# A change to a kernel

A Trainium2 kernel in Tile. Each change is traced through the code before it is run; then its result is given, and at the end why.

## The inputs

From the reference program:

~~~python
kernel_name = 'mk_prb_d2_jaxref_r8_b16a71'
~~~

The reference program's inputs, by name, type and shape:

~~~text
L0_attn_x: float32 [16, 256, 256]
L0_attn_w_qkv: float32 [768, 256]
L0_attn_w_swiglu: float32 [2048, 256]
L0_attn_w_out: float32 [256, 1024]
L0_ffn_gate_w: float32 [256, 32]
L0_ffn_e_bias: float32 [32]
L0_ffn_Wu: float32 [32, 256, 128]
L0_ffn_Wd: float32 [32, 128, 256]
L0_ffn_Wsu: float32 [256, 512]
L0_ffn_Wsd: float32 [512, 256]
L1_attn_Wq_w: float32 [256, 256]
L1_attn_Wq_b: float32 [256]
L1_attn_Wo_w: float32 [256, 256]
L1_attn_Wo_b: float32 [256]
L1_attn_rms_w: float32 [256]
L1_ffn_gate_w: float32 [8, 256]
L1_ffn_gate_b: float32 [8]
L1_ffn_w1: bfloat16 [8, 176, 256]
L1_ffn_w2: bfloat16 [8, 256, 176]
L1_ffn_w3: bfloat16 [8, 176, 256]
L1_ffn_sw1: bfloat16 [176, 256]
L1_ffn_sw2: bfloat16 [256, 176]
L1_ffn_sw3: bfloat16 [176, 256]
~~~

## The kernel

This version passes the check below. Parts that the changes do not touch are left out, as marked.

~~~python
from contextlib import ExitStack
import concourse.bass as bass
import concourse.tile as tile
from concourse import mybir
# ... lines 5 to 10 stand in the diff
AX = mybir.AxisListType
PSUM = bass.MemoryType.PSUM
P = 128
D = 256
KC = D // P
B, S = 16, 256
T = B * S
GT = 512
NG = T // GT
TT = GT // P
F0 = 1024
NF0 = F0 // P
E0, I0 = 32, 128
NGR, TOPG, TOPK0 = 4, 2, 4
SI = 512
NSI = SI // P
H, DK = 16, 16
# ... lines 28 to 39 stand in the diff
    r = np.arange(P)
    c[:, C_ID : C_ID + P] = np.eye(P)
    c[:, C_TRI : C_TRI + P] = r[:, None] <= r[None, :]
    c[:, C_ONE : C_ONE + P] = 1.0
    c[:, C_MASK + P : C_MASK + 2 * P] = np.where(r[None, :] <= r[:, None], 0.0, NEG)
    f = np.float32
    inv = f(1.0) / np.power(f(10000.0), np.arange(0, DK, 2, dtype=f) / f(DK))
    ang = np.arange(S, dtype=f)[:, None] * inv[None, :]
    cos, sin = np.cos(ang).astype(f), np.sin(ang).astype(f)
    both = np.concatenate([cos, cos], 1).reshape(2, P, DK)
    turn = np.concatenate([-sin, sin], 1).reshape(2, P, DK)
    c[:, C_COS : C_COS + 32] = both.transpose(1, 0, 2).reshape(P, 32)
    c[:, C_SIN : C_SIN + 32] = turn.transpose(1, 0, 2).reshape(P, 32)
    c[:, C_EO] = 0.25 * ((r // DK) % 2 == 0)
    c[:, C_EO + 1] = 0.25 * ((r // DK) % 2 == 1)
# ... lines 55 to 60 stand in the diff
@with_exitstack
# ... lines 62 to 68 stand in the diff
    nc = tc.nc
    xg = x.rearrange("(g t p) d -> g p t d", p=P, t=TT)
    og = out.rearrange("(g t p) d -> g p t d", p=P, t=TT)
    def kc_rows(ap):
        return ap.rearrange("(k p) n -> p k n", p=P)
    const = ctx.enter_context(tc.tile_pool(name="const", bufs=1))
    xpool = ctx.enter_context(tc.tile_pool(name="xres", bufs=1))
    wres = ctx.enter_context(tc.tile_pool(name="wres", bufs=1))
    cst = const.tile([P, C_END], F32, name="cst")
    nc.sync.dma_start(cst, consts)
    xs = [xpool.tile([P, TT, D], F32, tag=f"x{g}", name=f"x{g}") for g in range(NG)]
    nc.sync.dma_start(xs[0], xg[0])
    ident = cst[:, C_ID : C_ID + P]
    tri = cst[:, C_TRI : C_TRI + P]
    ones = cst[:, C_ONE : C_ONE + P]
    mask = cst[:, C_MASK : C_MASK + 2 * P]
    wqkvsu_t = wres.tile([P, KC, 3 * D + SI], F32, tag="wA", name="wqkvsu")
    nc.sync.dma_start(wqkvsu_t[:, :, : 3 * D], kc_rows(w_qkv))
    g0_t = const.tile([P, KC, E0], F32, name="g0")
    nc.sync.dma_start(g0_t, kc_rows(gate0))
    eb_t = const.tile([P, E0], F32, name="eb")
    nc.sync.dma_start(eb_t, e_bias.partition_broadcast(P))
    wsw_t = wres.tile([P, KC, 2 * F0], F32, tag="wB", name="wsw")
    nc.sync.dma_start(wsw_t, kc_rows(w_sw))
    nc.sync.dma_start(wqkvsu_t[:, :, 3 * D :], kc_rows(wsu))
# ... lines 94 to 99 stand in the diff
        yi = y.bitcast(I32)
        nc.vector.tensor_scalar(yi, v.bitcast(I32), 1, None, ALU.arith_shift_right)
        nc.vector.tensor_scalar(yi, yi, -1.0, float(0x5F3759DF), ALU.mult, ALU.add)
        for _ in range(4):
            nc.vector.tensor_tensor(t, y, y, ALU.mult)
# ... lines 105 to 111 stand in the diff
            nc.vector.bn_stats(st[:, t, :], xt[:, t, :])
            nc.vector.bn_aggr(mv[:, t, :], st[:, t, :])
        var = work.tile([P, TT], F32, tag="var", name="var")
        nc.vector.tensor_scalar(var, mv[:, :, 1], LN_EPS, None, ALU.add)
        rstd = rsqrt(work, var, TT, "ln")
# ... lines 117 to 123 stand in the diff
            junk = work.tile([P, D], F32, tag="junk", name="junk")
            nc.scalar.activation(junk, xn, AF.Square, accum_out=ssq[:, t : t + 1])
            nc.gpsimd.tensor_tensor(xt[:, t, :], xt[:, t, :], xn, ALU.add)
            xns.append(xn)
        for k in range(KC):
            tp = ps.tile([P, TT, P], F32, tag="a", name="tp")
            for t in range(TT):
                nc.tensor.transpose(tp[:, t, :], xns[t][:, k * P : (k + 1) * P], ident)
            flat = tp.rearrange("p t n -> p (t n)")
            if k % 2:
                nc.scalar.copy(xnT[:, k, :], flat)
            else:
                nc.vector.tensor_copy(xnT[:, k, :], flat)
        ms = work.tile([P, TT], F32, tag="ms", name="ms")
        nc.vector.tensor_scalar(ms, ssq, 1.0 / D, RMS_EPS, ALU.mult, ALU.add)
        return rsqrt(work, ms, TT, "rms")
# ... lines 140 to 165 stand in the diff
            sb = work.tile([P, GT], F32, tag="h", name="osb", bufs=4)
            if bias is not None:
                nc.scalar.activation(sb, oT[k], AF.Identity, bias=bias[:, k : k + 1])
            elif k % 2:
                nc.scalar.copy(sb, oT[k])
            else:
                nc.vector.tensor_copy(sb, oT[k])
            sbs.append(sb)
        for j in range(TT // 2):
            tp = ps.tile([P, 2, D], F32, tag="a", name="tpo")
            for t in range(2):
                for k in range(KC):
                    c = (2 * j + t) * P
                    nc.tensor.transpose(
                        tp[:, t, k * P : (k + 1) * P], sbs[k][:, c : c + P], ident
                    )
# ... lines 182 to 201 stand in the diff
                    lg[:, t, :], lambda k: xnT[:, k, t * P : (t + 1) * P], lambda k: g0_t[:, k, :]
                )
            sc = work.tile([P, TT, E0], F32, tag="sc", name="sc")
            nc.scalar.activation(sc, lg, AF.Exp, scale=-1.0)
            nc.vector.tensor_scalar(sc, sc, 1.0, None, ALU.add)
            nc.vector.reciprocal(sc, sc)
            sfc = work.tile([P, TT, E0], F32, tag="sfc", name="sfc", bufs=1)
            nc.vector.tensor_tensor(
                sfc, sc, eb_t.unsqueeze(1).to_broadcast([P, TT, E0]), ALU.add
            )
            g8 = work.tile([P, TT * NGR, 8], F32, tag="g8", name="g8", bufs=1)
            grp = sfc.rearrange("p t (g e) -> p (t g) e", g=NGR)
            for i in range(TT * NGR):
                nc.vector.max(g8[:, i, :], grp[:, i, :])
            gs = work.tile([P, TT, NGR], F32, tag="gs", name="gs", bufs=1)
            nc.vector.tensor_tensor(
                gs.rearrange("p t g -> p (t g)"), g8[:, :, 0], g8[:, :, 1], ALU.add
            )
            four = [P, TT, NGR, NGR]
            rival = gs.unsqueeze(2).to_broadcast(four)
            own = gs.unsqueeze(3).to_broadcast(four)
            ge = work.tile(four, F32, tag="ge", name="ge", bufs=1)
            gt = work.tile(four, F32, tag="gt", name="gt", bufs=1)
            nc.vector.tensor_tensor(ge, rival, own, ALU.is_ge)
            nc.vector.tensor_tensor(gt, rival, own, ALU.is_gt)
            lt = cst[:, C_LT : C_LT + 16].unsqueeze(1).to_broadcast([P, TT, 16])
            gef, gtf = (a.rearrange("p t i j -> p t (i j)") for a in (ge, gt))
            nc.vector.tensor_tensor(gef, gef, lt, ALU.mult)
            nc.vector.tensor_tensor(gtf, gtf, gef, ALU.max)
            rank = work.tile([P, TT * NGR], F32, tag="rank", name="rank", bufs=1)
            nc.vector.tensor_reduce(
                rank, gt.rearrange("p t i j -> p (t i) j"), AX.X, ALU.add
            )
            nc.vector.tensor_scalar(rank, rank, TOPG - 0.5, None, ALU.is_lt)
            nc.vector.tensor_tensor(
# ... lines 237 to 257 stand in the diff
                for j in range(2):
                    t = 2 * b + j
                    r = rs[:, t : t + 1]
                    lhs = lambda k, t=t: xnT[:, k, t * P : (t + 1) * P]
                    qk = ps.tile([P, 2, D], F32, tag="a", name="qk")
                    matmul_k(
                        qk.rearrange("p a d -> p (a d)"), lhs, lambda k: wqkvsu_t[:, k, : 2 * D]
                    )
                    v = ps.tile([P, D], F32, tag="d", name="v", bufs=2)
                    matmul_k(v, lhs, lambda k: wqkvsu_t[:, k, 2 * D : 3 * D])
                    ssq = work.tile([P, 2], F32, tag="ssq2", name="ssq2")
                    for a in range(2):
                        junk = work.tile([P, D], F32, tag="junk", name="junk2")
                        nc.scalar.activation(
                            junk, qk[:, a, :], AF.Square, scale=r, accum_out=ssq[:, a : a + 1]
                        )
                    ms = work.tile([P, 2], F32, tag="ms2", name="ms2")
                    nc.vector.tensor_scalar(ms, ssq, 1.0 / D, RMS_EPS, ALU.mult, ALU.add)
                    rr = rsqrt(work, ms, 2, "qk")
                    nq = work.tile([P, 1], F32, tag="nq", name="nq")
                    nk = work.tile([P, 1], F32, tag="nk", name="nk")
                    nc.vector.scalar_tensor_tensor(nq, rr[:, 0:1], -1.0, r, ALU.mult, ALU.mult)
                    nc.vector.tensor_tensor(nk, rr[:, 1:2], r, ALU.mult)
# ... lines 281 to 287 stand in the diff
                    )
                    wcs.append(wc.rearrange("p a d -> p (a d)"))
                    e1s.append(e1)
                ys = []
                for j in range(2):
                    cum = ps.tile([P, 2, D], F32, tag="a", name="cum")
                    cumf = cum.rearrange("p a d -> p (a d)")
                    for i in range(j + 1):
                        nc.tensor.matmul(
                            cumf,
                            lhsT=tri if i == j else ones,
                            rhs=wcs[i],
                            start=(i == 0),
                            stop=(i == j),
                        )
                    den = work.tile([P, D], F32, tag="den", name="den", bufs=1)
                    nc.vector.scalar_tensor_tensor(
                        den, cum[:, 1, :], 1e-6, e1s[j], ALU.add, ALU.mult
                    )
                    nc.vector.reciprocal(den, den)
                    y = work.tile([P, D], F32, tag="y", name="y")
                    nc.vector.tensor_tensor(y, cum[:, 0, :], den, ALU.mult)
                    ys.append(y)
                tp = ps.tile([P, KC, S], F32, tag="a", name="tpy")
                for j in range(2):
                    for k in range(KC):
                        nc.tensor.transpose(
# ... lines 315 to 322 stand in the diff
                for k in range(KC):
                    nc.tensor.matmul(
                        oT[k],
                        lhsT=wdn_t[:, c, k * P : (k + 1) * P],
                        rhs=h,
                        start=(c == 0),
                        stop=(c == NF0 + NSI - 1),
                    )
            for f in range(NF0):
                u = ps.tile([P, GT], F32, tag="a", name="u")
                gg = ps.tile([P, GT], F32, tag="a", name="gg")
                matmul_k(
                    gg,
                    lambda k: wsw_t[:, k, F0 + f * P : F0 + (f + 1) * P],
                    lambda k: yT[:, k, :],
                )
                matmul_k(u, lambda k: wsw_t[:, k, f * P : (f + 1) * P], lambda k: yT[:, k, :])
                sg = work.tile([P, GT], F32, tag="s", name="sg", bufs=2)
                nc.scalar.activation(sg, gg, AF.Silu)
                h = work.tile([P, GT], F32, tag="h", name="h", bufs=4)
                nc.vector.tensor_tensor(h, sg, u, ALU.mult)
                down(f, h)
            for f in range(NSI):
                u = ps.tile([P, GT], F32, tag="a", name="su")
                c = 3 * D + f * P
                matmul_k(u, lambda k: wqkvsu_t[:, k, c : c + P], lambda k: xnT[:, k, :])
                down(NF0 + f, relu2(u))
            add_back(work, ps, oT, xs[g], xs[g])
        def relu2(u):
            r = work.tile([P, GT], F32, tag="s", name="r", bufs=2)
            nc.scalar.activation(r, u, AF.Relu)
# ... lines 354 to 388 stand in the diff
    nc.gpsimd.dma_start(w3_t, kc_rows(w3))
    w2_t = wres.tile([P, NF1, D], F32, tag="wA", name="w2")
    full = (NF1 - 1) * P
    nc.gpsimd.dma_start(w2_t[:, : NF1 - 1, :], kc_rows(w2[:full, :]))
    nc.gpsimd.dma_start(w2_t[: F1 - full, NF1 - 1, :], w2[full:, :])
    wq_t = const.tile([P, KC, D], F32, name="wq")
    nc.sync.dma_start(wq_t, kc_rows(wq))
    wo_t = const.tile([P, KC, D], F32, name="wo")
    nc.sync.dma_start(wo_t, kc_rows(wo))
    bq_t = const.tile([P, D], F32, name="bq")
    nc.sync.dma_start(bq_t, bq.partition_broadcast(P))
    bo_t = const.tile([P, KC], F32, name="bo")
    nc.sync.dma_start(bo_t, bo)
    rw_t = const.tile([P, KC], F32, name="rw")
    nc.sync.dma_start(rw_t, rms_w)
    g1_t = const.tile([P, KC, E1], F32, name="g1")
    nc.sync.dma_start(g1_t, kc_rows(gate1))
    gb_t = const.tile([P, E1], F32, name="gb")
    nc.sync.dma_start(gb_t, gate_b.partition_broadcast(P))
    es_t = const.tile([E1 + 1, NF1 * P], F32, name="es")
    nc.sync.dma_start(es_t, esel)
    for k in range(KC):
        nc.vector.tensor_scalar(
            wq_t[:, k, :], wq_t[:, k, :], rw_t[:, k : k + 1], None, ALU.mult
        )
    with ExitStack() as l1:
        work = l1.enter_context(tc.tile_pool(name="work1", bufs=2))
        ps = l1.enter_context(tc.tile_pool(name="ps1", bufs=3, space=PSUM))
        def route1(xnT):
            lg = ps.tile([P, TT, E1], F32, tag="a", name="lg1")
            for t in range(TT):
                matmul_k(
                    lg[:, t, :], lambda k: xnT[:, k, t * P : (t + 1) * P], lambda k: g1_t[:, k, :]
                )
            n = [P, TT, E1]
            def small(tag):
                return work.tile(n, F32, tag=tag, name=tag)
            e, u, d, l, q = (small(f"sp{i}") for i in range(5))
            nc.scalar.activation(e, lg, AF.Abs)
            nc.scalar.activation(e, e, AF.Exp, scale=-1.0)
            nc.vector.tensor_scalar(u, e, 1.0, None, ALU.add)
            nc.vector.tensor_scalar(d, u, -1.0, None, ALU.add)
            nc.vector.tensor_scalar(q, d, 0.0, None, ALU.is_equal)
            nc.scalar.activation(l, u, AF.Ln)
            nc.vector.tensor_tensor(l, l, q, ALU.add)
            nc.vector.tensor_tensor(d, d, q, ALU.add)
            nc.vector.reciprocal(d, d)
            nc.vector.tensor_tensor(l, l, d, ALU.mult)
            nc.vector.tensor_tensor(l, l, e, ALU.mult)
            sp = small("sp")
            nc.vector.scalar_tensor_tensor(sp, lg, 0.0, l, ALU.max, ALU.add)
            pos = small("pos")
            nc.vector.tensor_scalar(pos, sp, 1e-37, None, ALU.max)
            y = rsqrt(work, pos.rearrange("p t e -> p (t e)"), TT * E1, "sq")
# ... lines 443 to 449 stand in the diff
            tp = ps.tile([E1 + 1, GT], F32, tag="a", name="tpc")
            for t in range(TT):
                nc.tensor.matmul(
                    tp[:, t * P : (t + 1) * P], lhsT=cw[:, t, :], rhs=ident, start=True, stop=True
                )
            cwT = work.tile([E1 + 1, GT], F32, tag="cwT", name="cwT")
            nc.vector.tensor_copy(cwT, tp)
            return cwT
        def attend(b, xnT, rs, oT):
            qv = work.tile([P, 2, D], F32, tag="qv", name="qv")
            qr = work.tile([P, 2, D], F32, tag="qr", name="qr")
            tmp = work.tile([P, 2, D], F32, tag="tmp", name="tmp")
            pq = ps.tile([P, 2, D], F32, tag="a", name="pq")
            for j in range(2):
                t = 2 * b + j
                matmul_k(
                    pq[:, j, :], lambda k: xnT[:, k, t * P : (t + 1) * P], lambda k: wq_t[:, k, :]
                )
                nc.vector.scalar_tensor_tensor(
                    qv[:, j, :], pq[:, j, :], rs[:, t : t + 1], bq_t, ALU.mult, ALU.add
                )
                v3, r3, t3 = (a[:, j, :].rearrange("p (h d) -> p h d", d=DK) for a in (qv, qr, tmp))
                hd = DK // 2
                cos = cst[:, C_COS + j * DK : C_COS + (j + 1) * DK].unsqueeze(1)
                sin = cst[:, C_SIN + j * DK : C_SIN + (j + 1) * DK].unsqueeze(1)
                nc.gpsimd.tensor_tensor(r3, v3, cos.to_broadcast([P, H, DK]), ALU.mult)
                half = [P, H, hd]
                nc.gpsimd.tensor_tensor(
                    t3[:, :, :hd], v3[:, :, hd:], sin[:, :, :hd].to_broadcast(half), ALU.mult
                )
                nc.gpsimd.tensor_tensor(
                    t3[:, :, hd:], v3[:, :, :hd], sin[:, :, hd:].to_broadcast(half), ALU.mult
                )
                nc.gpsimd.tensor_tensor(r3, r3, t3, ALU.add)
            tp = ps.tile([P, KC, S], F32, tag="a", name="tpq")
            for j in range(2):
                for c in range(KC):
                    nc.tensor.transpose(
                        tp[:, c, j * P : (j + 1) * P], qr[:, j, c * P : (c + 1) * P], ident
                    )
            kT = work.tile([P, KC, S], F32, tag="kT", name="kT")
            nc.scalar.copy(kT, tp)
            qT = []
            for par in range(2):
                a = work.tile([P, KC, S], F32, tag=f"qT{par}", name=f"qT{par}")
                nc.vector.tensor_scalar(
                    a, tp, cst[:, C_EO + par : C_EO + par + 1], None, ALU.mult
                )
                qT.append(a)
            sums = work.tile([P, 2, H], F32, tag="sums", name="sums")
            po = ps.tile([P, 2, D], F32, tag="d", name="po", bufs=1)
            def scores(i, r, heads, dst):
                n = (i + 1) * P
                nh = len(heads)
                sp = ps.tile([P, nh, n], F32, tag="a", name="sp")
                rows = slice(32 * r, 32 * r + 32)
                for s, (c, par) in enumerate(heads):
                    nc.tensor.matmul(
                        sp[:, s, :],
                        lhsT=qT[par][rows, c, i * P : (i + 1) * P],
                        rhs=kT[rows, c, :n],
# ... lines 511 to 513 left out
                m = mask[:, 2 * P - n :].unsqueeze(1).to_broadcast([P, nh, n])
                nc.vector.tensor_tensor(dst, sp, m, ALU.add)
                nm = work.tile([P, 4], F32, tag="nm", name="nm", bufs=4)
                nc.vector.tensor_reduce(nm[:, :nh], dst, AX.X, ALU.max, negate=True)
# ... lines 518 to 526 left out
            def flip(src, which):
                tp = ps.tile([P, 4, P], F32, tag="a", name="tpp")
                for s in range(4):
                    nc.tensor.transpose(tp[:, s, :], src[:, s, :], ident)
                sb = work.tile([P, 4, P], F32, tag="pT", name="pT", bufs=4)
                if which:
                    nc.scalar.copy(sb, tp)
                else:
                    nc.vector.tensor_copy(sb, tp)
                return sb
            for r in range(4):
                heads = [(c, par) for c in range(KC) for par in range(2)]
                s0 = work.tile([P, 4, P], F32, tag="sc", name="s0", bufs=4)
# ... lines 540 to 550 left out
                for c in range(KC):
                    s1 = work.tile([P, 2, S], F32, tag="sc", name="s1", bufs=4)
# ... lines 553 to 566 left out
            nc.vector.tensor_tensor(
                o.rearrange("p a (h d) -> p (a h) d", d=DK),
                po.rearrange("p a (h d) -> p (a h) d", d=DK),
                sums.rearrange("p a h -> p (a h)").unsqueeze(2).to_broadcast([P, 2 * H, DK]),
                ALU.mult,
            )
            tp = ps.tile([P, KC, S], F32, tag="a", name="tpo2")
            for j in range(2):
                for c in range(KC):
                    nc.tensor.transpose(
                        tp[:, c, j * P : (j + 1) * P], o[:, j, c * P : (c + 1) * P], ident
                    )
            nc.scalar.copy(oT[:, :, b * S : (b + 1) * S], tp)
        def mix1(g):
            xnT = work.tile([P, KC, GT], F32, tag="xnT", name="xnT1")
            rs = norms(work, ps, xs[g], xnT)
            cwT = route1(xnT)
            aT = work.tile([P, KC, GT], F32, tag="aT", name="aT")
            for b in range(GT // S):
                attend(b, xnT, rs, aT)
            return xnT, cwT, aT
        def experts1(g, xnT, cwT, aT):
            oT = [ps.tile([P, GT], F32, tag=f"o{k}", name=f"p{k}", bufs=1) for k in range(KC)]
            for c in range(NF1):
                n = min(P, F1 - c * P)
                h1 = ps.tile([P, GT], F32, tag="f", name="h1", bufs=2)
                h3 = ps.tile([P, GT], F32, tag="f", name="h3", bufs=2)
                matmul_k(
                    h1[:n], lambda k: w1_t[:, k, c * P : c * P + n], lambda k: xnT[:, k, :]
                )
                matmul_k(
                    h3[:n], lambda k: w3_t[:, k, c * P : c * P + n], lambda k: xnT[:, k, :]
                )
                cb = ps.tile([P, GT], F32, tag="f", name="cb", bufs=2)
# ... lines 601 to 603 left out
                s = work.tile([P, GT], F32, tag="s", name="s1", bufs=3)
                nc.scalar.activation(s[:n], h1[:n], AF.Silu)
                h = work.tile([P, GT], F32, tag="h", name="h1s", bufs=4)
                nc.vector.tensor_tensor(h[:n], s[:n], h3[:n], ALU.mult)
                nc.vector.tensor_tensor(h[:n], h[:n], cb[:n], ALU.mult)
# ... lines 609 to 611 left out
                        lhsT=w2_t[:n, c, k * P : (k + 1) * P],
                        rhs=h[:n],
                        start=(c == 0),
                        stop=False,
                    )
            for k in range(KC):
                for c in range(KC):
                    nc.tensor.matmul(
                        oT[k],
                        lhsT=wo_t[:, c, k * P : (k + 1) * P],
                        rhs=aT[:, c, :],
                        start=False,
                        stop=(c == KC - 1),
                    )
            res = work.tile([P, TT, D], F32, tag="res", name="res")
            add_back(work, ps, oT, xs[g], res, bias=bo_t)
            nc.sync.dma_start(og[g], res)
        nxt = mix1(0)
        for g in range(NG):
            cur = nxt
            if g + 1 < NG:
                nxt = mix1(g + 1)
            experts1(g, *cur)
def kernel(**inputs):
    import concourse.bacc as bacc
    import numpy as np
    from concourse.bass_utils import run_bass_kernel_spmd
    a = {k: np.asarray(v) for k, v in inputs.items()}
    c, sel = constants()
    w2 = np.concatenate(
        [a["L1_ffn_w2"].transpose(0, 2, 1).reshape(E1 * I1, D), a["L1_ffn_sw2"].T], 0
    )
    def up(w, sw):
        return np.concatenate([a[w].reshape(E1 * I1, D), a[sw]], 0).T
    arrays = {
        "x": a["L0_attn_x"].reshape(T, D),
        "w_qkv": a["L0_attn_w_qkv"].T,
        "w_sw": a["L0_attn_w_swiglu"].T,
# ... lines 650 to 657 stand in the diff
        "bq": a["L1_attn_Wq_b"],
        "wo": a["L1_attn_Wo_w"].T,
        "bo": a["L1_attn_Wo_b"].reshape(KC, P).T,
        "rms_w": a["L1_attn_rms_w"].reshape(KC, P).T,
        "gate1": a["L1_ffn_gate_w"].T,
        "gate_b": a["L1_ffn_gate_b"],
        "w1": up("L1_ffn_w1", "L1_ffn_sw1"),
        "w2": w2,
        "w3": up("L1_ffn_w3", "L1_ffn_sw3"),
        "consts": c,
        "esel": sel,
    }
    nc = bacc.Bacc("TRN2", target_bir_lowering=False, num_devices=1)
    sent, args = {}, []
    for name, v in arrays.items():
        v = np.ascontiguousarray(v)
        sent[f"in_{name}"] = v
        args.append(
            nc.dram_tensor(f"in_{name}", v.shape, mybir.dt.from_np(v.dtype), kind="ExternalInput").ap()
        )
    args.append(nc.dram_tensor("out", (T, D), F32, kind="ExternalOutput").ap())
    with tile.TileContext(nc) as tc:
        two_layers(tc, *args)
    r = run_bass_kernel_spmd(nc, [sent], core_ids=[0])
    return r.results[0]["out"].reshape(B, S, D)
~~~

## The check

Each version is built for the chip and then run in the instruction-level simulator with its race detector on. The run must end, and the outputs must be finite and agree with the reference within bounds. A version can fail by a data race, a semaphore race, a deadlock, NaN or inf, wrong values, a read of memory that it has not written, or a refusal by the build. The simulator fills memory that was never written with NaN and refuses most reads of bytes that still belong to an earlier tile. Tile gives a tile its slot at its first write; tiles of one tag take their slots in the order in which the code first writes them, while other ready work may be reordered; a deadlock over slots is found when the kernel is built.

## Change 1, to the kernel above

~~~diff
--- before.py
+++ after.py
@@ -5,6 +5,7 @@
 from concourse._compat import with_exitstack
 F32 = mybir.dt.float32
 I32 = mybir.dt.int32
+BF16 = mybir.dt.bfloat16
 U32 = mybir.dt.uint32
 AF = mybir.ActivationFunctionType
 ALU = mybir.AluOpType
@@ -28,12 +29,16 @@
 E1, I1, TOPK1 = 8, 176, 2
 F1 = (E1 + 1) * I1
 NF1 = -(-F1 // P)
+ET = 256
+ES = ET // P
+MT = (T * TOPK0 + E0 * (ET - 1)) // ET
 LN_EPS = 1e-5
 RMS_EPS = 1.1920929e-07
 NEG = -1e30
 C_ID, C_TRI, C_ONE, C_MASK = 0, 128, 256, 384
 C_COS, C_SIN, C_EO, C_LT, C_IOTA = 640, 672, 704, 706, 722
-C_END = 754
+C_ROW = 754
+C_END = 755
 def constants():
     import numpy as np
     c = np.zeros((P, C_END), np.float32)
@@ -55,6 +60,7 @@
     i = np.arange(NGR)
     c[:, C_LT : C_LT + 16] = (i[None, :] < i[:, None]).reshape(1, 16)
     c[:, C_IOTA : C_IOTA + 32] = np.arange(32)
+    c[:, C_ROW] = r
     sel = np.zeros((E1 + 1, NF1 * P), np.float32)
     sel[np.arange(F1) // I1, np.arange(F1)] = 1.0
     return c, sel
@@ -62,7 +68,7 @@
 def two_layers(
     ctx: ExitStack,
     tc: tile.TileContext,
-    x, w_qkv, w_sw, w_out, gate0, e_bias, wu, wd, wsu, wsd,
+    x, w_qkv, w_sw, w_out, gate0, e_bias, wud, wsu, wsd,
     wq, bq, wo, bo, rms_w, gate1, gate_b, w1, w2, w3,
     consts, esel, out,
 ):
@@ -94,6 +100,10 @@
     wdn_t = wres.tile([P, NF0 + NSI, D], F32, tag="wC", name="wdn")
     nc.sync.dma_start(wdn_t[:, :NF0, :], kc_rows(w_out))
     nc.sync.dma_start(wdn_t[:, NF0:, :], kc_rows(wsd))
+    tri_b = const.tile([P, P], BF16, name="tri_b")
+    nc.vector.tensor_copy(tri_b, tri)
+    ones_b = const.tile([P, P], BF16, name="ones_b")
+    nc.vector.tensor_copy(ones_b, ones)
     def rsqrt(pool, v, n, tag):
         y = pool.tile([P, n], F32, tag=f"{tag}y", name=f"{tag}y")
         t = pool.tile([P, n], F32, tag=f"{tag}t", name=f"{tag}t")
@@ -105,7 +115,7 @@
             nc.vector.scalar_tensor_tensor(t, t, -0.5, v, ALU.mult, ALU.mult)
             nc.vector.scalar_tensor_tensor(y, t, 1.5, y, ALU.add, ALU.mult)
         return y
-    def norms(work, ps, xt, xnT):
+    def norms(work, ps, xt, xnT, keep=None):
         st = work.tile([P, TT, 6], F32, tag="st", name="st")
         mv = work.tile([P, TT, 2], F32, tag="mv", name="mv")
         for t in range(TT):
@@ -117,7 +127,7 @@
         ssq = work.tile([P, TT], F32, tag="ssq", name="ssq")
         xns = []
         for t in range(TT):
-            xn = work.tile([P, D], F32, tag="xn", name="xn")
+            xn = keep[:, t, :] if keep is not None else work.tile([P, D], F32, tag="xn", name="xn")
             nc.vector.tensor_scalar(
                 xn, xt[:, t, :], mv[:, t, 0:1], rstd[:, t : t + 1], ALU.subtract, ALU.mult
             )
@@ -140,26 +150,30 @@
     def matmul_k(ps_ap, lhs, rhs):
         for k in range(KC):
             nc.tensor.matmul(ps_ap, lhsT=lhs(k), rhs=rhs(k), start=(k == 0), stop=(k == KC - 1))
-    def chosen(work, key, n, k, tag):
+    def one_hot(work, fi, n, k, tag):
+        oh = work.tile([P, TT * k, n], F32, tag=f"{tag}oh", name=f"{tag}oh", bufs=1)
+        nc.vector.tensor_tensor(
+            oh,
+            cst[:, C_IOTA : C_IOTA + n].unsqueeze(1).to_broadcast([P, TT * k, n]),
+            fi.unsqueeze(2).to_broadcast([P, TT * k, n]),
+            ALU.is_equal,
+        )
+        return oh
+    def chosen(work, key, n, k, tag, fi=None):
         m8 = work.tile([P, TT, 8], F32, tag=f"{tag}m8", name=f"{tag}m8")
         i8 = work.tile([P, TT, 8], U32, tag=f"{tag}i8", name=f"{tag}i8")
         for t in range(TT):
             nc.vector.max(m8[:, t, :], key[:, t, :])
             nc.vector.max_index(i8[:, t, :], m8[:, t, :], key[:, t, :])
-        fi = work.tile([P, TT, k], F32, tag=f"{tag}fi", name=f"{tag}fi")
-        nc.vector.tensor_copy(fi, i8[:, :, :k])
-        oh = work.tile([P, TT * k, n], F32, tag=f"{tag}oh", name=f"{tag}oh")
-        nc.vector.tensor_tensor(
-            oh,
-            cst[:, C_IOTA : C_IOTA + n].unsqueeze(1).to_broadcast([P, TT * k, n]),
-            fi.rearrange("p t k -> p (t k)").unsqueeze(2).to_broadcast([P, TT * k, n]),
-            ALU.is_equal,
-        )
+        if fi is None:
+            fi = work.tile([P, TT * k], F32, tag=f"{tag}fi", name=f"{tag}fi")
+        nc.vector.tensor_copy(fi.rearrange("p (t k) -> p t k", k=k), i8[:, :, :k])
+        oh = one_hot(work, fi, n, k, tag)
         sel = work.tile([P, TT, n], F32, tag=f"{tag}sel", name=f"{tag}sel")
         nc.vector.tensor_reduce(
             sel, oh.rearrange("p (t k) n -> p t n k", k=k), AX.X, ALU.add
         )
-        return sel
+        return sel, oh
     def add_back(work, ps, oT, xt, dst, bias=None):
         sbs = []
         for k in range(KC):
@@ -182,20 +196,27 @@
             s = slice(2 * j, 2 * j + 2)
             nc.vector.tensor_tensor(dst[:, s, :], xt[:, s, :], tp, ALU.add)
     with ExitStack() as l0:
-        wmoe = l0.enter_context(tc.tile_pool(name="wmoe", bufs=1))
+        keep = l0.enter_context(tc.tile_pool(name="keep", bufs=1))
         work = l0.enter_context(tc.tile_pool(name="work0", bufs=2))
         ps = l0.enter_context(tc.tile_pool(name="ps0", bufs=4, space=PSUM))
-        wu_t = wmoe.tile([P, KC, E0 * I0], F32, name="wu")
-        wd_t = wmoe.tile([P, E0, D], F32, name="wd")
-        wur, wdr = kc_rows(wu), wd.rearrange("p (e d) -> p e d", d=D)
-        for q in range(4):
-            c = slice(q * E0 * I0 // 4, (q + 1) * E0 * I0 // 4)
-            nc.sync.dma_start(wu_t[:, :, c], wur[:, :, c])
-            e = slice(q * E0 // 4, (q + 1) * E0 // 4)
-            nc.sync.dma_start(wd_t[:, e, :], wdr[:, e, :])
+        dram = l0.enter_context(tc.tile_pool(name="dram", bufs=1, space=bass.MemoryType.DRAM))
         for g in range(1, NG):
             nc.sync.dma_start(xs[g], xg[g])
-        def route0(xnT):
+        xns = [keep.tile([P, TT, D], F32, tag=f"xn{g}", name=f"xn{g}") for g in range(NG)]
+        xnTs = {}
+        firsts = keep.tile([P, NG * TT * TOPK0], F32, name="firsts")
+        ranks = keep.tile([P, NG * TT, E0], F32, name="ranks")
+        wks = keep.tile([P, NG * TT * TOPK0], F32, name="wks")
+        slots = keep.tile([P, NG * TT * TOPK0], U32, name="slots")
+        count = keep.tile([P, E0], BF16, name="count")
+        nc.vector.memset(count, 0.0)
+        eid = keep.tile([1, P], I32, name="eid")
+        x_sorted = dram.tile([MT * ET, D], F32, name="x_sorted")
+        y_sorted = dram.tile([MT * ET, D], F32, name="y_sorted")
+        xsr = x_sorted.rearrange("(m s p) d -> m p s d", p=P, s=ES)
+        ysr = y_sorted.rearrange("(m s p) d -> m p s d", p=P, s=ES)
+        wudr = wud.rearrange("(e p) n -> e p n", p=P)
+        def route0(g, xnT):
             lg = ps.tile([P, TT, E0], F32, tag="a", name="lg")
             for t in range(TT):
                 matmul_k(
@@ -237,21 +258,106 @@
                 grp, grp, rank.unsqueeze(2).to_broadcast([P, TT * NGR, 8]), ALU.mult
             )
             nc.vector.tensor_scalar(sfc, sfc, 0.0, None, ALU.add)
-            sel = chosen(work, sfc, E0, TOPK0, "r0")
-            nc.vector.tensor_tensor(sel, sel, sc, ALU.mult)
+            n = TT * TOPK0
+            sel, oh = chosen(work, sfc, E0, TOPK0, "r0", firsts[:, g * n : (g + 1) * n])
+            oh4 = oh.rearrange("p (t k) n -> p t k n", k=TOPK0)
+            nc.vector.tensor_tensor(
+                oh4,
+                oh4,
+                sc.unsqueeze(2).to_broadcast([P, TT, TOPK0, E0]),
+                ALU.mult,
+            )
+            wk = wks[:, g * n : (g + 1) * n]
+            nc.vector.tensor_reduce(wk, oh, AX.X, ALU.add)
+            wk3 = wk.rearrange("p (t k) -> p t k", k=TOPK0)
             ws = work.tile([P, TT], F32, tag="ws", name="ws")
-            nc.vector.tensor_reduce(ws, sel, AX.X, ALU.add)
+            nc.vector.tensor_reduce(ws, wk3, AX.X, ALU.add)
             nc.vector.tensor_scalar(ws, ws, 1e-20, None, ALU.add)
             nc.vector.reciprocal(ws, ws)
-            comb = work.tile([P, TT, E0], F32, tag="comb", name="comb")
+            nc.vector.tensor_scalar(ws, ws, 2.5, None, ALU.mult)
+            nc.vector.tensor_tensor(
+                wk3, wk3, ws.unsqueeze(2).to_broadcast([P, TT, TOPK0]), ALU.mult
+            )
+            selb = work.tile([P, TT, E0], BF16, tag="selb", name="selb")
+            nc.vector.tensor_copy(selb, sel)
+            rk = ps.tile([P, TT, E0], F32, tag="a", name="rk")
             for t in range(TT):
-                nc.vector.tensor_scalar(
-                    comb[:, t, :], sel[:, t, :], ws[:, t : t + 1], 2.5, ALU.mult, ALU.mult
-                )
-            return comb
-        def mix0(g):
-            xnT = work.tile([P, KC, GT], F32, tag="xnT", name="xnT")
-            rs = norms(work, ps, xs[g], xnT)
+                nc.tensor.matmul(rk[:, t, :], lhsT=tri_b, rhs=selb[:, t, :], start=True, stop=False)
+                nc.tensor.matmul(rk[:, t, :], lhsT=ones_b, rhs=count, start=False, stop=True)
+                nc.vector.tensor_tensor(count, count, selb[:, t, :], ALU.add)
+            nc.scalar.copy(ranks[:, g * TT : (g + 1) * TT, :], rk)
+        def place():
+            tot = ps.tile([P, E0], F32, tag="a", name="tot")
+            nc.tensor.matmul(tot, lhsT=ones_b, rhs=count, start=True, stop=True)
+            ni = work.tile([P, E0], I32, tag="ni", name="ni")
+            nc.vector.tensor_scalar(ni, tot, float(ET - 1), None, ALU.add)
+            nc.vector.tensor_scalar(ni, ni, ET.bit_length() - 1, None, ALU.arith_shift_right)
+            tiles = work.tile([P, E0], F32, tag="tiles", name="tiles", bufs=1)
+            nc.vector.tensor_copy(tiles, ni)
+            end = tiles
+            step = 1
+            while step < E0:
+                nxt = work.tile([P, E0], F32, tag="end", name="end")
+                nc.vector.tensor_copy(nxt[:, :step], end[:, :step])
+                nc.vector.tensor_tensor(
+                    nxt[:, step:], end[:, step:], end[:, : E0 - step], ALU.add
+                )
+                end = nxt
+                step *= 2
+            base = work.tile([P, E0], F32, tag="base", name="base", bufs=1)
+            nc.vector.tensor_tensor(base, end, tiles, ALU.subtract)
+            nc.vector.tensor_scalar(base, base, float(ET), -1.0, ALU.mult, ALU.add)
+            past = work.tile([P, E0], F32, tag="past", name="past", bufs=1)
+            nc.vector.tensor_scalar(
+                past, end, cst[:, C_ROW : C_ROW + 1], None, ALU.is_le
+            )
+            ecol = work.tile([P, 1], F32, tag="ecol", name="ecol", bufs=1)
+            nc.vector.tensor_reduce(ecol, past, AX.X, ALU.add)
+            nc.vector.tensor_scalar(ecol, ecol, float(E0 - 1), None, ALU.min)
+            erow = ps.tile([1, P], F32, tag="a", name="erow")
+            nc.tensor.matmul(erow, lhsT=ecol, rhs=ident, start=True, stop=True)
+            nc.vector.tensor_copy(eid, erow)
+            n = TT * TOPK0
+            for g in range(NG):
+                oh = one_hot(work, firsts[:, g * n : (g + 1) * n], E0, TOPK0, "r0")
+                at = work.tile([P, TT, E0], F32, tag="at", name="at")
+                nc.vector.tensor_tensor(
+                    at,
+                    ranks[:, g * TT : (g + 1) * TT, :],
+                    base.unsqueeze(1).to_broadcast([P, TT, E0]),
+                    ALU.add,
+                )
+                oh4 = oh.rearrange("p (t k) n -> p t k n", k=TOPK0)
+                nc.vector.tensor_tensor(
+                    oh4,
+                    oh4,
+                    at.unsqueeze(2).to_broadcast([P, TT, TOPK0, E0]),
+                    ALU.mult,
+                )
+                row = work.tile([P, TT * TOPK0], F32, tag="row", name="row")
+                nc.vector.tensor_reduce(row, oh, AX.X, ALU.add)
+                nc.vector.tensor_copy(slots[:, g * n : (g + 1) * n], row)
+                for t in range(TT):
+                    for k in range(TOPK0):
+                        c = g * n + t * TOPK0 + k
+                        ins = nc.gpsimd.indirect_dma_start(
+                            out=x_sorted,
+                            out_offset=bass.IndirectOffsetOnAxis(ap=slots[:, c : c + 1], axis=0),
+                            in_=xns[g][:, t, :],
+                            in_offset=None,
+                        ).ins
+                        if scattered:
+                            tc.declare_no_dep(ins, group="rows", reason="rows are distinct")
+                        tc.add_to_no_dep_group("rows", ins)
+                        scattered.append(ins)
+        scattered, loads = [], []
+        def prep0(g):
+            xnTs[g] = keep.tile([P, KC, GT], F32, tag="xnT", name="xnT", bufs=5)
+            rs = norms(work, ps, xs[g], xnTs[g], keep=xns[g])
+            route0(g, xnTs[g])
+            return rs
+        def mix0(g, rs):
+            xnT = xnTs[g]
             yT = work.tile([P, KC, GT], F32, tag="yT", name="yT", bufs=1)
             for b in range(GT // S):
                 wcs, e1s = [], []
@@ -281,7 +387,7 @@
                     e1 = work.tile([P, D], F32, tag="e1", name="e1")
                     nc.scalar.activation(e1, qk[:, 0, :], AF.Exp, scale=nq)
                     nc.gpsimd.tensor_scalar(e1, e1, 1.0, None, ALU.add)
-                    wc = work.tile([P, 2, D], F32, tag="wc", name="wc", bufs=3)
+                    wc = work.tile([P, 2, D], F32, tag="wc", name="wc", bufs=2)
                     nc.scalar.activation(wc[:, 1, :], qk[:, 1, :], AF.Exp, scale=nk)
                     nc.vector.scalar_tensor_tensor(
                         wc[:, 0, :], v, r, wc[:, 1, :], ALU.mult, ALU.mult
@@ -315,8 +421,7 @@
                             tp[:, k, j * P : (j + 1) * P], ys[j][:, k * P : (k + 1) * P], ident
                         )
                 nc.scalar.copy(yT[:, :, b * S : (b + 1) * S], tp)
-            comb = route0(xnT)
-            return xnT, yT, comb
+            return yT
         def dense0(g, xnT, yT):
             oT = [ps.tile([P, GT], F32, tag=f"o{k}", name=f"o{k}", bufs=1) for k in range(KC)]
             def down(c, h):
@@ -354,35 +459,80 @@
             a = work.tile([P, GT], F32, tag="h", name="a", bufs=4)
             nc.scalar.activation(a, r, AF.Square)
             return a
-        def experts0(g, xnT, comb):
-            for e in range(E0):
-                u = ps.tile([P, GT], F32, tag="a", name="eu")
-                matmul_k(
-                    u, lambda k: wu_t[:, k, e * I0 : (e + 1) * I0], lambda k: xnT[:, k, :]
-                )
-                a = relu2(u)
-                for j in range(TT // 2):
-                    o = ps.tile([P, 2, D], F32, tag="d", name="ed", bufs=2)
-                    for i in range(2):
-                        t = 2 * j + i
-                        nc.tensor.matmul(
-                            o[:, i, :],
-                            lhsT=a[:, t * P : (t + 1) * P],
-                            rhs=wd_t[:, e, :],
-                            start=True,
-                            stop=True,
-                        )
-                        xt = xs[g][:, t, :]
-                        nc.vector.scalar_tensor_tensor(
-                            xt, o[:, i, :], comb[:, t, e : e + 1], xt, ALU.mult, ALU.add
-                        )
-        nxt = mix0(0)
+        def expert_tile(m):
+            xr = work.tile([P, ES, D], F32, tag="xr", name="xr", bufs=2)
+            load = nc.sync.dma_start(xr, xsr[m]).ins
+            for ins in scattered if m == 0 else []:
+                tc.add_manual_dep(
+                    load,
+                    ins.name,
+                    mybir.DependencyInfo(mybir.DependencyClass.Sync, mybir.DependencyReason.DATA),
+                    reason="the rows have landed",
+                )
+            w = work.tile([P, 2 * I0 + D], F32, tag="w", name="w", bufs=2)
+            with tc.issue_after(loads[-1] if loads else load):
+                v = nc.sync.value_load(eid[0:1, m : m + 1], min_val=0, max_val=E0 - 1)
+            loads.append(nc.sync.dma_start(w, wudr[v]).ins)
+            tp = ps.tile([P, KC, ET], F32, tag="a", name="tpx")
+            for k in range(KC):
+                for i in range(ES):
+                    nc.tensor.transpose(
+                        tp[:, k, i * P : (i + 1) * P], xr[:, i, k * P : (k + 1) * P], ident
+                    )
+            xT = work.tile([P, KC, ET], F32, tag="xT", name="xT")
+            nc.vector.tensor_copy(xT, tp)
+            u = ps.tile([P, ET], F32, tag="d", name="eu", bufs=2)
+            matmul_k(u, lambda k: w[:, k * I0 : (k + 1) * I0], lambda k: xT[:, k, :])
+            r = work.tile([P, ET], F32, tag="er", name="er")
+            nc.scalar.activation(r, u, AF.Relu)
+            a = work.tile([P, ET], F32, tag="ea", name="ea")
+            nc.gpsimd.tensor_tensor(a, r, r, ALU.mult)
+            o = ps.tile([P, ES, D], F32, tag="a", name="ed")
+            for i in range(ES):
+                nc.tensor.matmul(
+                    o[:, i, :],
+                    lhsT=a[:, i * P : (i + 1) * P],
+                    rhs=w[:, 2 * I0 :],
+                    start=True,
+                    stop=True,
+                )
+            y = work.tile([P, ES, D], F32, tag="ey", name="ey")
+            nc.scalar.copy(y, o)
+            nc.sync.dma_start(ysr[m], y)
+        def combine(g):
+            n = TT * TOPK0
+            for t in range(TT):
+                for k in range(TOPK0):
+                    c = g * n + t * TOPK0 + k
+                    y = work.tile([P, D], F32, tag="yk", name="yk", bufs=4)
+                    nc.gpsimd.indirect_dma_start(
+                        out=y,
+                        out_offset=None,
+                        in_=y_sorted,
+                        in_offset=bass.IndirectOffsetOnAxis(ap=slots[:, c : c + 1], axis=0),
+                    )
+                    xt = xs[g][:, t, :]
+                    nc.vector.scalar_tensor_tensor(
+                        xt, y, wks[:, c : c + 1], xt, ALU.mult, ALU.add
+                    )
+        done, rss = 0, []
         for g in range(NG):
-            xnT, yT, comb = nxt
-            dense0(g, xnT, yT)
+            while len(rss) < min(NG, 2 * g + 3):
+                rss.append(prep0(len(rss)))
+            if g == 0:
+                yT = mix0(0, rss[0])
+            if len(rss) == NG and not scattered:
+                place()
+            dense0(g, xnTs[g], yT)
             if g + 1 < NG:
-                nxt = mix0(g + 1)
-            experts0(g, xnT, comb)
+                yT = mix0(g + 1, rss[g + 1])
+            if g >= NG // 2:
+                upto = MT * (g - NG // 2 + 1) // (NG - NG // 2)
+                while done < upto:
+                    expert_tile(done)
+                    done += 1
+        for g in range(NG):
+            combine(g)
     w1_t = wres.tile([P, KC, F1], F32, tag="wB", name="w1")
     nc.gpsimd.dma_start(w1_t, kc_rows(w1))
     w3_t = wres.tile([P, KC, F1], F32, tag="wC", name="w3")
@@ -443,7 +593,7 @@
             nc.vector.tensor_tensor(sp, sp, y.rearrange("p (t e) -> p t e", e=E1), ALU.mult)
             key = small("key")
             nc.vector.tensor_tensor(key, sp, gb_t.unsqueeze(1).to_broadcast(n), ALU.add)
-            sel = chosen(work, key, E1, TOPK1, "r1")
+            sel, _ = chosen(work, key, E1, TOPK1, "r1")
             cw = work.tile([P, TT, E1 + 1], F32, tag="cw", name="cw")
             nc.vector.memset(cw, 1.0)
             nc.vector.tensor_tensor(cw[:, :, :E1], sel, sp, ALU.mult)
@@ -650,8 +800,13 @@
         "w_out": a["L0_attn_w_out"].T,
         "gate0": a["L0_ffn_gate_w"],
         "e_bias": a["L0_ffn_e_bias"],
-        "wu": a["L0_ffn_Wu"].transpose(1, 0, 2).reshape(D, E0 * I0),
-        "wd": a["L0_ffn_Wd"].transpose(1, 0, 2).reshape(I0, E0 * D),
+        "wud": np.concatenate(
+            [
+                a["L0_ffn_Wu"].reshape(E0, KC, P, I0).transpose(0, 2, 1, 3).reshape(E0, P, KC * I0),
+                a["L0_ffn_Wd"],
+            ],
+            2,
+        ).reshape(E0 * P, KC * I0 + D),
         "wsu": a["L0_ffn_Wsu"],
         "wsd": a["L0_ffn_Wsd"],
         "wq": a["L1_attn_Wq_w"].T,
~~~

### Trace

1. Hunks in order.
- `BF16`; `ET = 256`, `ES = 2`, `MT = (16384 + 32*255) // 256 = 24544 // 256 = 95`; `C_ROW = 754` holds the partition index; `wu`, `wd` become `wud`.
- `tri_b`, `ones_b`: bf16 copies in `const`.
- `norms` writes `xn` into `keep[:, t, :]` when given.
- `one_hot` split out, tag `{tag}oh` with `bufs=1`; `chosen` takes `fi` and returns `oh`.
- Pool `wmoe` replaced by `keep` (`xn0..7`, `firsts`, `ranks`, `wks`, `slots`, `count`, `eid`, `xnT` with `bufs=5`) and DRAM tiles `x_sorted`, `y_sorted`.
- `route0` adds weights `wks`, PSUM `rk` (tag `a`), the running `count`.
- `place`: tile counts, `base`, `eid`, `slots`, 128 indirect scatters.
- `prep0`, `mix0(g, rs)`; `wc` drops to `bufs=2`.
- `expert_tile`, `combine` and a new driver loop replace `experts0`.
- Layer 1 unpacks `sel, _`; the host packs `wud`.

2. SBUF space for layer 0, bytes per partition.
- `const`: `cst` 3020, `g0` 256, `eb` 128, `tri_b`/`ones_b` 512, `wq`/`wo` 4096, `bq` 1024, `es` 6656, small rest about 150: about 15.9 KB.
- `xres` 8 × 4096 = 32768. `wres`: `wA` max(10240, 13×1024 = 13312), `wB` 16384, `wC` max(12288, 12672): 42368.
- `keep`: `xn` 32768, `xnT` 20480, `ranks` 4096, three of 512, `eid` 512, `count` 64: 59456, against 65536 for the removed `wmoe`.
- `work0`, kept large tags: `h` 8192, `s` 4096, `yT` 4096, `wc` 4096, `junk`, `e1`, `y` 2048 each, `den` 1024, `r0oh` 2048, routing about 5000: about 34.7 KB. The `xn` and `xnT` tags leave this pool.
- New tags: `xr`, `w`, `xT`, `ey`, `yk` 4096 each, `er`, `ea` 2048 each, `at` 1024, small about 1500: about 27.1 KB.
- Total about 212.3 KB against about 208 KiB = 212992 bytes. The margin lies within the rounded items and tile padding, so the sum cannot be settled to the byte. A refusal for space is possible, not shown. PSUM stays at `a` 4, `d` 2, `o0`, `o1`: 8 banks.

3. Slots of `xnT`, five. g=0 preps groups 0–2, g=1 preps 3–4, holding 1..4 once `dense0(0)` is done. g=2 preps 5 and 6: five earlier tiles exist, 0 and 1 are released after `dense0(0)` and `dense0(1)`, both written earlier in the code. g=3 preps 7 into the slot of 2. No tile waits on later code. `wc` holds two live tiles per `b`, which `bufs=2` covers. `end` reads the previous tile while writing the next: two slots suffice, `tiles` has its own tag.

4. Ranks. `tri[p, q] = p <= q` as `lhsT` gives the inclusive count over tokens; `ones_b` against `count` adds earlier tiles. `count` is per partition and reaches at most 32, exact in bf16. For each t the `start=True` matmul clears the bank's bits, writes its columns, and the second matmul adds onto them before the next t starts; earlier columns keep their data. `count` is set by `memset` before the first read, and its update follows the matmul read as a tracked write-after-read.

5. `place` arithmetic. `ni = (tot + 255) >> 8`; `base = (end - tiles)*256 - 1`; slot = inclusive rank + base. With 512 tokens for expert 0: tiles 2, slots 0..511; with 530: tiles 3, slots 0..529. Slots are distinct, and the largest lies below `sum(tiles)*256 <= 95*256 = 24320`, exact in fp32. `ecol[p]` counts experts with `end <= p`, capped at 31, so `eid[0, m]` is in range for m = 0..94; all 128 entries are written. `firsts`, `ranks` are complete: `place` runs at g=3 after `prep0(7)`. The scatters name the whole `x_sorted`, declared independent; one index per partition, unique within each DMA.

6. Order scatter to load. For m = 0, `add_manual_dep(load, ins.name, Sync ...)` ties the load to all 128 scatters. Later loads have no manual edge, but each scatter names `out=x_sorted`, and `declare_no_dep` is set only on the scatters, so the tile's access history still holds for readers. Whether an edge is drawn from every group member to loads 1..94 is builder behaviour that the printed lines do not show; a race is possible here.

7. Who writes the bytes that `dma_start(xr, xsr[m])` reads? The only writer of `x_sorted` is the scatter: 128 DMAs × 128 rows = 16384 rows, of 24320. No memset or fill of `x_sorted` is printed in the diff. So 7936 rows are never written, on every input and every schedule.
- First trips: expert 0 with n tokens owns ⌈n/256⌉ tiles; its last tile has unwritten rows unless n is a multiple of 256. With n = 530, m = 2 reads rows 512..767, of which 530..767 were never written.
- Last trip: m = 94 reads rows 24064..24319, written only if `sum(tiles) = 95`, and even then 31 tiles' worth of padding rows lies among the 95 tiles.
- `upto` runs 23, 47, 71, 95, so every tile is loaded in full. The read of unwritten DRAM is certain, most likely within the first few tiles at g=4.

8. What follows that read. If the simulator does not stop at the DMA, the rows arrive as the NaN fill. `nc.tensor.transpose(tp..., xr[:, i, ...], ident)` moves them into columns of `xT`; the matmul into `u` makes those token columns NaN; `Relu`, the square and the matmul into `o` carry them into the matching rows of `y` and `y_sorted`. As a pure permutation the transpose keeps NaN to padding tokens; as a product with `ident` it would spread over the block. `combine` gathers only rows named in `slots`, yet its `in_=y_sorted` spans a tile with NaN rows. NaN thus stands in SBUF, PSUM and DRAM on the way; whether it reaches `out` depends on the transpose.

9. Remaining operands. `value_load` on the sync engine reads `eid`, written by VectorE in `place`. `wud` row layout `[k*I0 + i | D]` matches `w[:, k*I0:(k+1)*I0]` and `w[:, 2*I0:]`. GpSimd's `a = r*r` touches SBUF only. Indirect DMAs are issued from GpSimd, as the Trainium skill page "DMA: Bandwidth & Descriptors" requires. `tensor_tensor(count, count, selb...)` is a bf16 elementwise add, not a reduction. `y_sorted` is written in all 95 tiles before `combine` in the code, and `combine` updates `xs[g]` after `dense0`.

10. Weighing. A build refusal for space (step 2) would come first but is unproven. The race of step 6 is only possible. The read of never-written rows of `x_sorted` (step 7) is certain and precedes any NaN that it produces (step 8). The forecast is a failure at the `xr` load from `xsr[m]`, with NaN as the second reading and a pass only if padding rows are tolerated throughout.

Verdict before the run: it reads memory that it has not written, or goes out of bounds (chance of passing: 17 in 100).

### Result

The version produced NaN or inf.

~~~text
NonfiniteError: x_sorted_124 has 16384 nan elements, 25%
~~~

## Trying a fix

Step 7 found it. The 16384 NaN elements, 25% of a 65536-element `xsr[m]` view, are 64 of its 256 rows of `x_sorted_124`, left by the scatters. A fill must precede every scatter.

~~~diff
--- before.py
+++ after.py
@@ -214,4 +214,10 @@
         x_sorted = dram.tile([MT * ET, D], F32, name="x_sorted")
         y_sorted = dram.tile([MT * ET, D], F32, name="y_sorted")
+        zero = work.tile([P, D], F32, tag="yk", name="zero", bufs=4)
+        nc.vector.memset(zero, 0.0)
+        fill = nc.sync.dma_start(
+            x_sorted.rearrange("(n p) d -> p n d", p=P),
+            zero.unsqueeze(1).to_broadcast([P, MT * ES, D]),
+        ).ins
         xsr = x_sorted.rearrange("(m s p) d -> m p s d", p=P, s=ES)
         ysr = y_sorted.rearrange("(m s p) d -> m p s d", p=P, s=ES)
@@ -350,4 +356,10 @@
                             tc.declare_no_dep(ins, group="rows", reason="rows are distinct")
                         tc.add_to_no_dep_group("rows", ins)
+                        tc.add_manual_dep(
+                            ins,
+                            fill.name,
+                            mybir.DependencyInfo(mybir.DependencyClass.Sync, mybir.DependencyReason.DATA),
+                            reason="the zeros have landed",
+                        )
                         scattered.append(ins)
         scattered, loads = [], []
~~~

The fill writes 190 × 128 = 24320 rows, all of `x_sorted`, and every scatter waits for it, so padding rows stay zero through `y_sorted`. `zero` borrows one of the four `yk` slots, adding no SBUF. The risks are the repeated source in one DMA, the manual edges beside the group declaration, and a race between scatters and later loads that the NaN hid. The rest of the routing arithmetic holds, so a pass is likelier. Chance of passing: 77 in 100.

The patched version passed the check.

The run confirms, in the simulator and not on a chip, that filling `x_sorted` before the scatters removes the fault. This cures it: every row has a writer before a load reads it. The patch adds a DMA over all of `x_sorted`, makes every scatter wait for it, and writes 16384 rows twice. Zeroing `xr` would not help, since the load overwrites it.

## Why change 1 failed

The rule that decides the case comes from the check: memory that was never written holds NaN, so a tile loaded whole needs a writer for each row, padding included. The kernel before the change had no DRAM scratch tensor; its experts read `xnT`, which was written in full.

On a chip (not run) what the padding would hold is not known. The matmuls keep tokens apart, and `combine` gathers only rows in `slots`. The Trainium skill page "TensorE: Matmul & The Clock Gate" describes a transpose as a product with the identity; whether a NaN row spreads there was not tested, so harm is unsettled.

The trace in hindsight. Step 7 decided it, and it holds. Step 10 ranked NaN as a later consequence, but the simulator reported the unwritten rows directly as NaN in `x_sorted`, so the spread followed in step 8 was likely never reached. Step 2's doubt about space is settled: the version built and ran. Step 6 rested on unseen builder behaviour; the patched version keeps those dependency lines and clears the race detector, which settles it for the simulator only. Step 8's question about the transpose stays open for the chip.

To carry over. When a change scatters rows into a padded DRAM scratch tensor and later loads it in whole tiles, count the rows written against the rows loaded, and look for a fill that covers the difference and is ordered before the loads. Where the fill also covers rows that the scatters write, as here, it must be ordered before those scatters too.
